# A change to a kernel

A Trainium2 kernel in raw Bass. Each change is traced through the code before it is run; then its result is given, and at the end why.

## The inputs

From the reference program:

~~~python
kernel_name = 'mk_prb_d2_jaxref_r8_0aa1d8'
~~~

The reference program's inputs, by name, type and shape:

~~~text
L0_attn_hidden_states: float32 [4, 1024, 256]
L0_attn_attention_mask: int32 [2, 512]
L0_attn_ln_g: float32 [256]
L0_attn_ln_b: float32 [256]
L0_attn_Wq: float32 [256, 256]
L0_attn_bq: float32 [256]
L0_attn_Wqa: float32 [256, 256]
L0_attn_bqa: float32 [256]
L0_attn_Wk: float32 [256, 256]
L0_attn_bk: float32 [256]
L0_attn_Wka: float32 [256, 256]
L0_attn_bka: float32 [256]
L0_attn_Wv: float32 [256, 256]
L0_attn_bv: float32 [256]
L0_ffn_lut: float32 [16]
L0_ffn_gate_idx: int32 [688, 256]
L0_ffn_up_idx: int32 [688, 256]
L0_ffn_down_idx: int32 [256, 688]
L1_attn_w_qkv: float32 [768, 256]
L1_attn_b_qkv: float32 [768]
L1_attn_w_o: float32 [256, 256]
L1_attn_b_o: float32 [256]
L1_ffn_gate_weight: float32 [8, 256]
L1_ffn_gate_w: float32 [8, 176, 256]
L1_ffn_up_w: float32 [8, 176, 256]
L1_ffn_down_w: float32 [8, 256, 176]
L1_ffn_sh_gate_w: float32 [352, 256]
L1_ffn_sh_up_w: float32 [352, 256]
L1_ffn_sh_down_w: float32 [256, 352]
~~~

## The kernel

This version passes the check below. Parts that the changes do not touch are left out, as marked.

~~~python
from contextlib import ExitStack
import concourse.bass as bass
from concourse import mybir
F32 = mybir.dt.float32
F32R = mybir.dt.float32r
BF16 = mybir.dt.bfloat16
I32 = mybir.dt.int32
ALU = mybir.AluOpType
ACT = mybir.ActivationFunctionType
AX = mybir.AxisListType
P = 128
B, S, D = 4, 1024, 256
KD = D // P
BLK = 512
NB = B * S // BLK
TT = BLK // P
NT = B * S // P
EPS = 1e-5
SCALE0 = 1.0 / D ** 0.5
F0 = 688
C0 = 6
F0C = [116] * 5 + [F0 - 5 * 116]
LUT = 16
FLAT0 = 4 * F0 + C0 * D
LC = 480
NLC = -(-FLAT0 // LC)
WQ, WK, WV, WQA, WKA = range(5)
H, HD = 16, D // 16
NX, FX, FS = 8, 176, 352
F1 = NX * FX + FS
CX = NX * FX // P
F1C = [P] * CX + [120, 120, 112]
C1 = len(F1C)
PART = 3
VW = 32
LANE = 32
def wait(eng, sem, value):
    if not isinstance(value, int) or value > 0:
        eng.wait_ge(sem, value)
def split3(pe, out, w_hi, w_lo, x_hi, x_lo, first, last):
# ... lines 41 to 57 stand in the diff
        dve.wait_ge(done, 1)
        dve.tensor_scalar(mean[:], work[:, 0, :], 0.5, None, ALU.mult).then_inc(done, 1)
        dve.wait_ge(done, 2)
        dve.scalar_tensor_tensor(work[:, 3, :], work[:, 1, :], 0.25, work[:, 1, :], ALU.mult, ALU.mult).then_inc(done, 1)
        dve.wait_ge(done, 5)
        dve.scalar_tensor_tensor(var[:], work[:, 2, :], 1.0 / D, work[:, 3, :], ALU.mult, ALU.add).then_inc(done, 1)
        dve.wait_ge(done, steps)
    return run, (done, steps)
def build(nc, a, out, stop_after=None):
    with ExitStack() as whole:
        def persistent(name, shape, dt, ctx=whole):
            return ctx.enter_context(nc.sbuf_tensor(name, shape, dt))
        def sem(name):
            return whole.enter_context(nc.semaphore(name))
        x_sb = persistent("x_sb", [P, NT, D], F32)
        ident = persistent("ident", [P, P], F32)
        mean = persistent("mean", [P, NT], F32)
        var = persistent("var", [P, NT], F32)
        rstd = persistent("rstd", [P, NT], F32)
        shift = persistent("shift", [P, NT], F32)
        stats = persistent("stats", [P, NT, 6], F32)
        pair = persistent("stat_work", [P, 4, NT], F32)
# ... lines 80 to 92 stand in the diff
            block = whole.enter_context(nc.Block())
            @block.sync
# ... lines 95 to 101 stand in the diff
    w_lo = sb("w_lo", [P, 5, KD, D], F32R)
    f_hi = sb("f_hi", [P, NLC * LC], F32R)
    f_lo = sb("f_lo", [P, NLC * LC], F32R)
    bias = sb("bias", [P, 5, KD], F32)
    rstd_h = sb("rstd_h", [P, NT], F32)
    shift_h = sb("shift_h", [P, NT], F32)
    ones = sb("ones", [P, BLK], F32)
    def gate_up(t, w, k, c):
        lo = (2 * w + k) * F0 + sum(F0C[:c])
        return t[:, lo:lo + F0C[c]]
    def down(t, c):
        return t[0:F0C[c], 4 * F0 + c * D:4 * F0 + (c + 1) * D]
    with ExitStack() as ctx:
        def st(name, shape, dt):
            return sb(name, shape, dt, ctx)
        def pb(name, shape):
            return ctx.enter_context(nc.psum_tensor(name, shape, F32))
        w_raw = st("w_raw", [P, 5, KD, D], F32)
        b_raw = st("b_raw", [P, 5, KD], F32)
        ln_g, ln_b = st("ln_g", [P, KD], F32), st("ln_b", [P, KD], F32)
        idx = st("idx", [P, NLC * LC], I32)
        lut, lut_lo = st("lut", [P, LUT], F32), st("lut_lo", [P, LUT], F32R)
        lut_hi = st("lut_hi", [P, LUT], F32R)
        d_hi, d_lo = st("d_hi", [P, LUT, P], F32R), st("d_lo", [P, LUT, P], F32R)
        mask = st("mask", [P, 4, LC], F32R)
# ... lines 127 to 167 stand in the diff
            act.wait_ge(stat_step, 3)
# ... lines 169 to 215 stand in the diff
            dve.wait_ge(stat_step, 1)
            dve.tensor_tensor(small[:, 3, :], rstd[:], rstd[:], ALU.mult).then_inc(stat_step, 1)
            dve.wait_ge(stat_step, 2)
            dve.tensor_tensor(small[:, 1, :], var[:], small[:, 3, :], ALU.mult).then_inc(stat_step, 1)
            dve.scalar_tensor_tensor(shift[:], mean[:], -1.0, rstd[:], ALU.mult, ALU.mult).then_inc(stat_step, 1)
            dve.wait_ge(root_ready, 2)
            dve.reciprocal(small[:, 0, :], small[:, 2, :]).then_inc(stat_step, 1)
            dve.wait_ge(stat_step, 5)
            dve.tensor_tensor(rstd_h[:], rstd[:], small[:, 0, :], ALU.mult).then_inc(stat_step, 1)
# ... lines 225 to 254 stand in the diff
    xt_hi, xt_lo = sb("xt_hi", [P, 2 * KD, BLK], F32R), sb("xt_lo", [P, 2 * KD, BLK], F32R)
    q_sb, e_sb, sum_sb, rc_sb = (sb(n, [P, KD, BLK]) for n in ("q_sb", "e_sb", "sum_sb", "rc_sb"))
    pool1, sum2, pool2, mixed = (sb(n, [P, KD, BLK]) for n in ("pool1", "sum2", "pool2", "mixed"))
# ... lines 258 to 260 left out
    ps = scope.enter_context(nc.psum_tensor("ps0", [P, 8, 512], F32))
    proj = ps[:, 0:2, :]
    ring = ps[:, 2:6, :]
# ... lines 264 to 274 stand in the diff
        with eng.Fori(1, B - 1) as b:
            for u in range(2):
                body(b * 2 + u, u, False)
        for u in range(2):
            body((B - 1) * 2 + u, u, u == 1)
    @block.tensor
    def _(pe):
        def transposes(m, first=False):
            for t in range(2 * KD):
# ... lines 284 to 287 left out
                for j in range(TT):
                    ins = pe.transpose(ring[:, t, j * P:(j + 1) * P], tok[:, j, k * P:(k + 1) * P], ident[:])
                ins.then_inc(xt_ps, 1)
        def projection(i, first, hi, lo):
            for c in range(KD):
                for k in range(KD):
                    o = slice(c * P, (c + 1) * P)
                    ins = split3(pe, proj[:, c, :], w_hi[:, i, k, o], w_lo[:, i, k, o], hi[:, first + k, :],
                                 lo[:, first + k, :], k == 0, k == KD - 1)
                ins.then_inc(proj_ps, 1)
        def gate_and_up(n, c):
# ... lines 299 to 302 left out
            for w in range(2):
                for k in range(KD):
                    ins = split3(pe, ring[0:F0C[c], r + w, :], gate_up(f_hi, w, k, c), gate_up(f_lo, w, k, c),
# ... lines 306 to 322 left out
        transposes(0, first=True)
# ... lines 324 to 418 left out
    def _(pool):
        def hidden_low(n, c):
            wait(pool, hid_hi_ok, n * C0 + c + 1)
            f = slice(0, F0C[c])
            pool.tensor_tensor(hid_lo[f, c % 2, :], hid[f, c % 2, :], hid_hi[f, c % 2, :],
                               ALU.subtract).then_inc(hid_lo_ok, 1)
        def body(n, u, last):
            hidden_low(n, 0)
            hidden_low(n, 1)
            for c in range(KD):
                wait(pool, exp_ok, n * 2 * KD + c + 1)
                pool.tensor_tensor(q_sb[:, c, :], q_sb[:, c, :], e_sb[:, c, :], ALU.mult).then_inc(times_ok, 1)
            hidden_low(n, 2)
            hidden_low(n, 3)
            hidden_low(n, 4)
            for c in range(KD):
                wait(pool, exp_ok, n * 2 * KD + KD + c + 1)
                pool.tensor_tensor(q_sb[:, c, :], mixed[:, c, :], e_sb[:, c, :], ALU.mult).then_inc(times_ok, 1)
            hidden_low(n, 5)
        steps(pool, body)
    @block.vector
    def _(dve):
        def once_normalised(m):
            wait(dve, xt_ps, m * 4)
            for j in range(TT):
# ... lines 444 to 449 stand in the diff
                dve.tensor_tensor(xt_lo[:, t, :], ring[:, t, :], xt_hi[:, t, :], ALU.subtract).then_inc(xt_lo_ok, 1)
        def hidden(n, c):
            wait(dve, silu_ok, n * C0 + c + 1)
            wait(dve, gu_ps, n * 2 * C0 + 2 * c + 2)
            if c >= 2:
                wait(dve, hid_lo_ok, n * C0 + c - 1)
            f = slice(0, F0C[c])
            dve.tensor_tensor(hid[f, c % 2, :], silu[f, c % 2, :], ring[f, 2 * (c % 2) + 1, :],
                              ALU.mult).then_inc(hid_ok, 1)
# ... lines 459 to 469 left out
        def weighted(n, which):
            for c in range(KD):
                k = 2 * KD * n + KD * which + c
                wait(dve, recip_ok, k + 1)
                wait(dve, times_ok, k + 1)
                dve.tensor_tensor(rc_sb[:, c, :], rc_sb[:, c, :], q_sb[:, c, :], ALU.mult).then_inc(weight_ok, 1)
# ... lines 476 to 481 stand in the diff
            for c in range(KD):
                wait(dve, chi_ok, n * 2 * KD + c + 1)
# ... lines 484 to 489 stand in the diff
            reciprocal(n, 0, 0)
            hidden(n, 2)
            reciprocal(n, 0, 1)
# ... lines 493 to 512 left out
            for c in range(KD):
                wait(dve, proj_ps, n * 5 * KD + 4 * KD + c + 1)
                wait(dve, pooled_ok, n * 2 * KD + KD + c + 1)
                dve.scalar_tensor_tensor(mixed[:, c, :], proj[:, c, :], bias[:, WV, c:c + 1], pool2[:, c, :],
                                         ALU.add, ALU.mult).then_inc(attn_ok, 1)
            for h in range(TT // 2):
                wait(dve, acc_ps, n * 2 + h + 1)
# ... lines 520 to 581 stand in the diff
        wait(act, gu_loaded, 8 * 16)
        for w in range(2):
            for k in range(KD):
                act.activation(gu_hi[:, w, k, :], gu[:, w, k, :], ACT.Copy).then_inc(hi_ok, 1)
        wait(act, dn_loaded, (1 + C1 - CX) * 16)
        for h in range(2):
            c = slice(h * C1 // 2, (h + 1) * C1 // 2)
            act.activation(dn_hi[:, c, :], dn[:, c, :], ACT.Copy).then_inc(hi_ok, 1)
# ... lines 590 to 593 left out
    def _(pool):
# ... lines 595 to 600 left out
        for t, n in ((before8, NX), (before4, NX // 2)):
            pool.affine_select(out=t[:], in_=t[:], compare_op=ALU.is_gt, fill=0.0, base=0,
                               pattern=[[0, TT], [1, n], [-1, n]], channel_multiplier=0).then_inc(masks, 1)
        for r in range(PART):
            rows = expert_of[r * LANE:(r + 1) * LANE, :]
            pool.affine_select(out=rows, in_=rows, compare_op=ALU.is_ge, fill=0.0, base=0,
                               pattern=[[1, CX * P]], channel_multiplier=-FX).then_inc(masks, 1)
            wait(pool, masks, 7 + 2 * r)
            pool.affine_select(out=rows, in_=rows, compare_op=ALU.is_ge, fill=0.0, base=FX - 1,
                               pattern=[[-1, CX * P]], channel_multiplier=FX).then_inc(masks, 1)
# ... lines 611 to 620 stand in the diff
        wait(dve, hi_ok, 1)
        dve.tensor_tensor(qkv_lo[:], qkv[:], qkv_hi[:], ALU.subtract).then_inc(lo_dve, 1)
        wait(dve, hi_ok, 2)
        dve.tensor_tensor(rt_lo[:], rt[:], rt_hi[:], ALU.subtract).then_inc(lo_dve, 1)
# ... lines 625 to 638 stand in the diff
                 rt_hi, rt_lo, expert_of, before8, before4, w_parts, bv_row, bo_row, qk_bias):
    def sb(name, shape, dt=F32):
        return scope.enter_context(nc.sbuf_tensor(name, shape, dt, side="right"))
    x_tok = sb("x_tok1", [P, TT, D])
# ... lines 643 to 665 left out
     x2_ok, out_ok, ones_ok, ident_bf_ok) = (sem(n) for n in names)
# ... lines 667 to 670 left out
    block = scope.enter_context(nc.Block())
# ... lines 672 to 821 left out
        def body(n, par, last):
            first_part(n, 0)
            first_part(n, 1)
            for c in range(2, NQK):
                second_part(n, c - 2)
                first_part(n, c)
            second_part(n, NQK - 2)
            second_part(n, NQK - 1)
            wait(act, route, n + 1)
            act.activation(score[:], logit[:], ACT.Exp).then_inc(exp_ok, 1)
            silu_of(n, 0)
            for i in range(1, C1):
                silu_of(n, i)
                hidden_high(n, i - 1)
                if i - 1 in TURN_AT and not last:
                    transposed(n + 1, 1 - par, TURN_AT.index(i - 1))
            hidden_high(n, C1 - 1)
# ... lines 839 to 850 left out
        def body(n, par, last):
            for c in range(NQK):
                wait(pool, part2, n * NQK + c + 1)
                pool.tensor_tensor(parts[:, c, 2, :], rest[:, c, :], parts[:, c, 1, :],
                                   ALU.subtract).then_inc(part3, 1)
            for i in range(C1):
                hidden_low(n, i)
            for h in range(TT // 2):
                wait(pool, x2_ok, n * 2 + h + 1)
                t = bass.ds(n * TT + 2 * h, 2)
                pool.tensor_tensor(x_sb[:, t, :], x_sb[:, t, :],
                                   bo_row[:].rearrange("p (o d) -> p o d", o=1).broadcast_to([P, 2, D]),
                                   ALU.add).then_inc(out_ok, 1)
# ... lines 864 to 866 left out
    def _(sp):
        def store(b, u, base):
            for c in range(NQK):
                wait(sp, part3, base * NQK + c + 1)
                dram = scratch["q_parts" if c < KD else "k_parts"]
                rows = slice((c % KD) * P, (c % KD + 1) * P)
                dst = dram[bass.ds(b, 1), :, rows, u * BLK:(u + 1) * BLK]
                sp.dma_start(dst.rearrange("b r p t -> p (b r) t"), parts[:, c, :, :]).then_inc(parts_out[c], 16)
            wait(sp, v_ok, base * 2 + 2)
            sp.dma_start(scratch["v"][bass.ds(base * TT, TT), :, :].rearrange("n p f -> p n f"),
                         v_sb[:].rearrange("p n h w -> p n (h w)")).then_inc(v_out, 16)
        with sp.Fori(0, B) as b:
            for u in range(S // BLK):
                store(b, u, b * (S // BLK) + u)
        wait(sp, v_out, NB * 16)
        for p in parts_out:
# ... lines 883 to 889 stand in the diff
            for j in range(TT):
                t = bass.ds(m * TT + j, 1)
                dve.tensor_scalar(x_tok[:, j, :], x_sb[:, t, :], rstd[:, t], shift[:, t], ALU.mult,
                                  ALU.add).then_inc(xtok, 1)
        def transposed_low(m, par, k):
            wait(dve, xt_hi_ok, m * KD + k + 1)
            dve.tensor_tensor(xt_lo[:, par, k, :], misc, xt_hi[:, par, k, :], ALU.subtract).then_inc(xt_lo_ok, 1)
# ... lines 897 to 906 left out
        def ranks(chain, out_rank, values, before, n, g):
            shape = [P, TT, g, g]
# ... lines 909 to 918 left out
        done = [0]
# ... lines 920 to 960 left out
        def body(n, par, last):
# ... lines 962 to 965 left out
            dve.tensor_tensor(logit[:], logits, top[:].rearrange("p (t a) -> p t a", a=1).broadcast_to([P, TT, NX]),
                              ALU.subtract).then_inc(route, 1)
            for c in range(NQK):
                wait(dve, part1, n * NQK + c + 1)
                wait(dve, part3, (n - 1) * NQK + c + 1)
                dve.scalar_tensor_tensor(rest[:, c, :], ring[:, c, :], qk_bias[:, c:c + 1], parts[:, c, 0, :],
                                         ALU.add, ALU.subtract).then_inc(rest_ok, 1)
            for h in range(2):
# ... lines 974 to 979 stand in the diff
                                  ALU.add).then_inc(v_ok, 1)
            route_groups(n)
            for i in range(C1):
# ... lines 983 to 1003 left out
HG = 4
NHG = H // HG
NG = B * NHG
KT = S // P
HALF = S // 2
STEPS = 2 * KT
UNITS = HG * KT * 2
PER_STEP = UNITS // STEPS
LEAD = 3
ROWS = 6 * HD
# ... lines 1014 to 1022 left out
    before = sum(len(TASKS[g]) for g in range(hg)) + [t[1:] for t in TASKS[hg]].index((task, arg))
    return b * PER_BATCH + before + 1 - CARRIED - (1 if isinstance(b, int) and b == B else 0)
def run_layer1_attention(nc, a, scope, sem, x_sb, ident, scratch, out):
    def sb(name, shape, dt=F32):
        return scope.enter_context(nc.sbuf_tensor(name, shape, dt))
    q_stack, k_stack = (sb(n, [P, NHG, HG, S], BF16) for n in ("q_stack", "k_stack"))
    v_cur = sb("v_cur", [P, NHG, KT, HG * VW])
    probs = sb("probs", [P, 2, HG, HALF])
    o_sb = sb("o_sb", [P, HALF])
    att = sb("att", [P, KT, D])
    at_hi, at_lo = sb("at_hi", [P, KD, HALF], F32R), sb("at_lo", [P, KD, HALF], F32R)
# ... lines 1034 to 1039 stand in the diff
    ps = scope.enter_context(nc.psum_tensor("ps2", [P, 8, 512], F32))
    scores = ps[:, 0:4, :].rearrange("p (u j) n -> p u j n", u=2)
    maxima, o_ps, spare = ps[:, 4:6, :], ps[:, 6, :], ps[:, 7, :]
    qk_in = [sem(f"at_qk_in{i}") for i in range(NHG)]
    v_in = [sem(f"at_v_in{i}") for i in range(NHG)]
    names = ("at_wo_in at_wo_hi at_wo_lo at_ones at_ident at_scores_ps at_exp at_pv at_max_ps at_reduced at_min at_o_out "
             "at_spare_ps at_spare_done at_split at_m_in at_inv at_high at_out").split()
    (wo_in, wo_hi_ok, wo_lo_ok, ones_ok, ident_ok, scores_ps, exp_ok, pv_ok, max_ps, reduced, min_ok, o_out, spare_ps,
     spare_done, split_ok, m_in, inv_ok, high_ok, out_done) = (sem(n) for n in names)
    TAIL = [(task, arg) for _, task, arg in TASKS[0][:CARRIED]]
    block = scope.enter_context(nc.Block())
# ... lines 1051 to 1056 left out
        for i, (at, task, arg) in enumerate(TASKS[hg]):
# ... lines 1058 to 1061 left out
    def max_units(b, hg, s, last):
        ahead, at = (1, s + LEAD) if s < STEPS - LEAD else (2, s + LEAD - STEPS)
# ... lines 1064 to 1069 left out
    def _(sp):
# ... lines 1071 to 1094 left out
        def body(b, last):
            for hg in range(NHG):
                g = b * NHG + hg
                if not (last and hg >= NHG - 2):
                    wait(sp, scores_ps, (g - 1) * STEPS * 2)
                    load_qk(b + (hg + 2) // NHG, (hg + 2) % NHG)
                if not (last and hg == NHG - 1):
                    wait(sp, pv_ok, (g - 2) * STEPS)
                    load_v(b + (hg + 1) // NHG, (hg + 1) % NHG)
                for s in range(STEPS):
                    for task, arg in tasks_at(b, hg, s):
                        if task == "project":
                            store(b, hg, *arg)
                        if task == "maxima":
                            turn_maxima(task_number(b, hg, task, arg), (hg + 1) % NHG)
        batches(sp, body)
        for o in range(2):
            store(B, 0, 1, o)
        sp.wait_ge(out_done, 4 * B * 16)
# ... lines 1114 to 1132 stand in the diff
                    pool.wait_ge(scores_ps, (b * NHG + hg) * STEPS * 2 + 1)
                    split_maxima(b * NHG + hg + 1)
        split_maxima(0)
        batches(pool, body)
    @block.tensor
    def _(pe):
        def score_block(b, hg, t, s, pair):
            if s == 0 and pair == 0:
# ... lines 1141 to 1144 left out
            for jj in range(2):
                j = 2 * pair + jj
                ins = pe.matmul(scores[:, pair, jj, :], k_stack[0:ROWS + PART, hg, j, kt * P:(kt + 1) * P],
# ... lines 1148 to 1154 left out
        def weighted_values(b, hg, t, s):
# ... lines 1156 to 1161 left out
            for j in range(HG):
                ins = pe.matmul(o_ps[32 * j:32 * j + VW, :], v_cur[:, hg, kt, j * VW:(j + 1) * VW],
# ... lines 1164 to 1203 left out
        for pair in range(2):
# ... lines 1205 to 1261 left out
        def body(b, last):
            for hg in range(NHG):
                g = b * NHG + hg
                for s in range(STEPS):
                    exponentials(g * STEPS + s, s)
                    if s == KT:
                        take_out(b, hg, 0)
                    if s == 0 and not (isinstance(b, int) and b == 0 and hg == 0):
                        take_out(b, hg, 1)
                    for task, arg in tasks_at(b, hg, s - 1):
                        if task == "features":
                            high(task_number(b, hg, task, arg), arg)
                        if task == "maxima":
                            maxima_out(g + 1, task_number(b, hg, task, arg))
# ... lines 1276 to 1320 left out
        def body(b, last):
            for hg in range(NHG):
                for s in range(STEPS):
                    if s == STEPS - LEAD and not (last and hg == NHG - 1):
                        whole_maxima(b * NHG + hg + 1, (hg + 1) % NHG)
                    for unit_of in max_units(b, hg, s, last):
                        reduce_block(*unit_of)
                    for task, arg in tasks_at(b, hg, s):
                        if task != "maxima":
                            spare_task(task_number(b, hg, task, arg), b, hg, task, arg)
# ... lines 1331 to 1362 left out
~~~

## The check

Each version is built for the chip and then run in the instruction-level simulator with its race detector on. The run must end, and the outputs must be finite and agree with the reference within bounds. A version can fail by a data race, a semaphore race, a deadlock, NaN or inf, wrong values, a read of memory that it has not written, or a refusal by the build. The simulator fills memory that was never written with NaN and refuses most reads of bytes that still belong to an earlier tile. The race detector takes semaphore waits and drains, with what follows from them, as order. Queue order serves between TensorE's matmuls and transposes, except in the row-tile case below; on another engine it does not order a compute instruction's write after an earlier compute instruction's read, whatever the distance. It also counts as data races, when nothing orders them, two engines on one PSUM bank and 32-partition quadrant, reads included; two matmuls from different row tiles of one tiling mode into one bank and quadrant; and two Pool instructions in which different Q7 cores both read or both write the same 16 partitions, the cores being counted from each operand's start partition. A wait on an engine's compute instruction covers its earlier compute instructions. Most reads of SBUF or PSUM bytes last written under another tensor's name are refused, padding included.

## Change 1, to the kernel above

~~~diff
--- before.py
+++ after.py
@@ -41,17 +41,12 @@
     pe.matmul(out, w_hi, x_hi, start=first, stop=False, skip_group_check=True)
     pe.matmul(out, w_lo, x_hi, start=False, stop=False, skip_group_check=True)
     return pe.matmul(out, w_hi, x_lo, start=False, stop=last, skip_group_check=True)
-def layer_norm_stats(nc, sem, x_sb, mean, var, raw, name):
-    rows_done, done = sem(f"{name}_rows_done"), sem(f"{name}_stats_done")
+def layer_norm_stats(sem, mean, var, raw, name):
+    done = sem(f"{name}_stats_done")
     stats, work = raw
     steps = 6
     def run(dve):
-        with dve.Fori(0, NB) as n:
-            for j in range(TT):
-                t = bass.ds(n * TT + j, 1)
-                dve.bn_stats(stats[:, t, :], x_sb[:, t, :]).then_inc(rows_done, 1)
         mean_e, mean_o = stats[:, :, 1], stats[:, :, 4]
-        dve.wait_ge(rows_done, NT)
         dve.tensor_tensor(work[:, 0, :], mean_e, mean_o, ALU.add).then_inc(done, 1)
         dve.tensor_tensor(work[:, 1, :], mean_e, mean_o, ALU.subtract).then_inc(done, 1)
         dve.tensor_tensor(work[:, 2, :], stats[:, :, 2], stats[:, :, 5], ALU.add).then_inc(done, 1)
@@ -80,13 +75,28 @@
         eps_col = persistent("eps_col", [P, 1], F32)
         x_loaded = sem("x_loaded")
         stored = sem("stored")
+        ahead = ExitStack()
+        raw = {n: ahead.enter_context(nc.sbuf_tensor(n, shape, F32, side="right")) for n, shape in
+               (("gu_raw", [P, 2, KD, F1]), ("qkv_raw", [P, KD, 3 * D]), ("rt_raw", [P, KD, NX]))}
+        raw_in = {n: sem(f"l1_{n}_loaded") for n in ("gu", "qkv")}
+        def load_ahead(sp):
+            qkv, rt, gu = raw["qkv_raw"], raw["rt_raw"], raw["gu_raw"]
+            sp.dma_start(qkv[:], a["w_qkv"].rearrange("(k p) o -> p k o", p=P)).then_inc(raw_in["qkv"], 16)
+            sp.dma_start(rt[:], a["router"].rearrange("(k p) o -> p k o", p=P)).then_inc(raw_in["qkv"], 16)
+            for w, (routed_w, shared_w) in enumerate((("gate_w", "sh_gate"), ("up_w", "sh_up"))):
+                for k in range(KD):
+                    rows = slice(k * P, (k + 1) * P)
+                    sp.dma_start(gu[:, w, k, 0:NX * FX].rearrange("p (n f) -> p n f", n=NX),
+                                 a[routed_w][:, rows, :].rearrange("n p f -> p n f")).then_inc(raw_in["gu"], 16)
+                    sp.dma_start(gu[:, w, k, NX * FX:F1], a[shared_w][rows, :]).then_inc(raw_in["gu"], 16)
         with ExitStack() as layer0:
             prepare_and_run_layer0(nc, a, layer0, sem, x_sb, ident, mean, var, rstd, shift, (stats, pair),
-                                   eps_col, x_loaded)
+                                   eps_col, x_loaded, load_ahead)
         if stop_after != 0:
             scratch = {n: nc.dram_tensor(n, [B, PART, D, S], BF16) for n in ("q_parts", "k_parts")}
             scratch["v"] = nc.dram_tensor("v_scratch", [NT, P, H * VW], F32)
-            run_layer1_ffn(nc, a, whole, sem, x_sb, ident, mean, var, rstd, shift, (stats, pair), eps_col, scratch)
+            run_layer1_ffn(nc, a, ahead, sem, x_sb, ident, mean, var, rstd, shift, (stats, pair), eps_col, scratch,
+                           raw, raw_in)
         if stop_after is None:
             run_layer1_attention(nc, a, whole, sem, x_sb, ident, scratch, out)
         if stop_after in (0, 1):
@@ -95,7 +105,8 @@
             def _(sp):
                 sp.dma_start(out.rearrange("b (n p) d -> p (b n) d", p=P), x_sb[:]).then_inc(stored, 16)
                 sp.wait_ge(stored, 16)
-def prepare_and_run_layer0(nc, a, scope, sem, x_sb, ident, mean, var, rstd, shift, stat_raw, eps_col, x_loaded):
+def prepare_and_run_layer0(nc, a, scope, sem, x_sb, ident, mean, var, rstd, shift, stat_raw, eps_col, x_loaded,
+                           load_ahead):
     def sb(name, shape, dt, ctx=scope):
         return ctx.enter_context(nc.sbuf_tensor(name, shape, dt))
     w_hi = sb("w_hi", [P, 5, KD, D], F32R)
@@ -127,41 +138,59 @@
         small = st("small", [P, 4, NT], F32)
         pb_bias, pb_hi, pb_lo = pb("pb_bias", [P, 512]), pb("pb_hi", [P, 2, 512]), pb("pb_lo", [P, 2, 512])
         w_loaded, small_loaded, idx_loaded = sem("w_loaded"), sem("small_loaded"), sem("idx_loaded")
+        lut_loaded, gate_loaded = sem("lut_loaded"), sem("gate_loaded")
         idx_zero, ident_ready, ident_zero = sem("idx_zero"), sem("ident_ready"), sem("ident_zero")
-        lut_split, diag_ready, mask_ready, mask_used = (sem("lut_split"), sem("diag_ready"), sem("mask_ready"),
-                                                        sem("mask_used"))
+        lut_split, diag_hi, diag_lo, mask_ready, mask_used = (sem("lut_split"), sem("diag_hi"), sem("diag_lo"),
+                                                              sem("mask_ready"), sem("mask_used"))
         weights_kept = sem("weights_kept")
         bias_ps, bias_ready, w_scaled, w_hi_ready, w_lo_ready = (sem("bias_ps"), sem("bias_ready"), sem("w_scaled"),
                                                                  sem("w_hi_ready"), sem("w_lo_ready"))
         stat_step, root_ready = sem("stat_step"), sem("root_ready")
         constants = sem("constants")
-        stats_of, stats_kept = layer_norm_stats(nc, sem, x_sb, mean, var, stat_raw, "ln0")
+        x_rows = sem("x_rows")
+        stats_of, stats_kept = layer_norm_stats(sem, mean, var, stat_raw, "ln0")
+        def lut_chunks(eng, body):
+            body(0, 0)
+            with eng.Fori(0, (NLC - 1) // 2) as m:
+                body(2 * m + 1, 1)
+                body(2 * m + 2, 0)
         block = ctx.enter_context(nc.Block())
         @block.sync
         def _(sp):
-            sp.wait_ge(idx_zero, 1)
             for w, name in enumerate(("gate_idx", "up_idx")):
                 sp.dma_start(idx[:, 2 * w * F0:2 * (w + 1) * F0].rearrange("p (k f) -> p k f", k=KD),
-                             a[name].rearrange("(k p) f -> p k f", p=P)).then_inc(idx_loaded, 16)
+                             a[name].rearrange("(k p) f -> p k f", p=P)).then_inc(idx_loaded if w else gate_loaded, 16)
+            sp.wait_ge(idx_zero, 1)
             for c in range(C0):
                 f = sum(F0C[:c])
                 sp.dma_start(down(idx, c), a["down_idx"][f:f + F0C[c], :]).then_inc(idx_loaded, 16)
             sp.dma_start(x_sb[:], a["x"].rearrange("(n p) d -> p n d", p=P)).then_inc(x_loaded, 16)
         @block.scalar
         def _(act):
-            act.dma_start(lut[:], a["lut"].rearrange("(o n) -> o n", o=1).broadcast_to([P, LUT])).then_inc(small_loaded, 16)
+            act.dma_start(lut[:], a["lut"].rearrange("(o n) -> o n", o=1).broadcast_to([P, LUT])).then_inc(lut_loaded, 16)
             act.dma_start(ln_g[:], a["ln_g"]).then_inc(small_loaded, 16)
             act.dma_start(ln_b[:], a["ln_b"]).then_inc(small_loaded, 16)
             for i, name in enumerate(("q", "k", "v", "qa", "ka")):
                 act.dma_start(w_raw[:, i, :, :], a["W" + name].rearrange("(k p) o -> p k o", p=P)).then_inc(w_loaded, 16)
                 act.dma_start(b_raw[:, i, :], a["b" + name]).then_inc(small_loaded, 16)
-            with act.Fori(0, NLC) as i:
+            act.wait_ge(lut_split, 2)
+            act.wait_ge(ident_ready, 1)
+            for j in range(LUT):
+                act.activation(d_lo[:, j, :], ident[:], ACT.Copy, scale=lut_lo[:, j:j + 1].bitcast(F32)).then_inc(diag_lo, 1)
+            def keep(i, par):
                 act.wait_ge(mask_used, i * LUT + 4 + LUT)
-                act.activation(f_hi[:, bass.ds(i * LC, LC)], pb_hi[:, 0, 0:LC], ACT.Copy).then_inc(weights_kept, 1)
-                act.activation(f_lo[:, bass.ds(i * LC, LC)], pb_lo[:, 0, 0:LC], ACT.Copy).then_inc(weights_kept, 1)
-            act.wait_ge(w_scaled, 3 * KD)
-            for i in range(5):
-                act.activation(w_hi[:, i, :, :], w_raw[:, i, :, :], ACT.Copy).then_inc(w_hi_ready, 1)
+                act.activation(f_hi[:, bass.ds(i * LC, LC)], pb_hi[:, par, 0:LC], ACT.Copy).then_inc(weights_kept, 1)
+                act.activation(f_lo[:, bass.ds(i * LC, LC)], pb_lo[:, par, 0:LC], ACT.Copy).then_inc(weights_kept, 1)
+                if isinstance(i, int):
+                    act.wait_ge(bias_ps, 3 * KD)
+                    for w in (WQ, WK, WV):
+                        for k in range(KD):
+                            act.activation(w_raw[:, w, k, :], w_raw[:, w, k, :], ACT.Copy,
+                                           scale=ln_g[:, k:k + 1]).then_inc(w_scaled, 1)
+                    act.wait_ge(w_scaled, 3 * KD)
+                    for w in range(5):
+                        act.activation(w_hi[:, w, :, :], w_raw[:, w, :, :], ACT.Copy).then_inc(w_hi_ready, 1)
+            lut_chunks(act, keep)
             act.wait_ge(*stats_kept)
             act.wait_ge(constants, 2)
             act.activation(small[:, 0, :], var[:], ACT.Sqrt, bias=eps_col[:]).then_inc(root_ready, 1)
@@ -169,47 +198,50 @@
             act.activation(small[:, 2, :], small[:, 1, :], ACT.Sqrt, bias=eps_col[:]).then_inc(root_ready, 1)
         @block.gpsimd
         def _(pool):
-            pool.memset(idx[:], 0).then_inc(idx_zero, 1)
             pool.memset(ident[:], 0.0).then_inc(ident_zero, 1)
             pool.wait_ge(ident_zero, 1)
             pool.affine_select(out=ident[:], in_=ident[:], compare_op=ALU.not_equal, fill=1.0, base=0,
                                pattern=[[-1, P]], channel_multiplier=1).then_inc(ident_ready, 1)
+            pool.memset(idx[:, 4 * F0:], 0).then_inc(idx_zero, 1)
+            for w in range(5):
+                pool.wait_ge(w_hi_ready, w + 1)
+                pool.tensor_tensor(w_lo[:, w, :, :], w_raw[:, w, :, :], w_hi[:, w, :, :],
+                                   ALU.subtract).then_inc(w_lo_ready, 1)
+            pool.wait_ge(w_lo_ready, 5)
         @block.vector
         def _(dve):
             dve.memset(ones[:], 1.0).then_inc(constants, 1)
             dve.memset(eps_col[:], EPS).then_inc(constants, 1)
-            dve.wait_ge(small_loaded, 8 * 16)
+            dve.wait_ge(lut_loaded, 16)
             dve.tensor_copy(lut_hi[:], lut[:]).then_inc(lut_split, 1)
             dve.wait_ge(lut_split, 1)
             dve.tensor_tensor(lut_lo[:], lut[:], lut_hi[:], ALU.subtract).then_inc(lut_split, 1)
             dve.wait_ge(ident_ready, 1)
-            dve.wait_ge(lut_split, 2)
-            for j in range(LUT):
-                dve.tensor_scalar(d_hi[:, j, :], ident[:], lut_hi[:, j:j + 1].bitcast(F32), None,
-                                  ALU.mult).then_inc(diag_ready, 1)
-                dve.tensor_scalar(d_lo[:, j, :], ident[:], lut_lo[:, j:j + 1].bitcast(F32), None,
-                                  ALU.mult).then_inc(diag_ready, 1)
-            dve.wait_ge(idx_loaded, (2 + C0) * 16)
-            with dve.Fori(0, NLC) as i:
+            dve.wait_ge(gate_loaded, 16)
+            def masks(i, par):
+                first = isinstance(i, int)
                 for j in range(LUT):
+                    if first:
+                        dve.tensor_scalar(d_hi[:, j, :], ident[:], lut_hi[:, j:j + 1].bitcast(F32), None,
+                                          ALU.mult).then_inc(diag_hi, 1)
                     dve.wait_ge(mask_used, i * LUT + j + 1)
                     dve.tensor_scalar(mask[:, j % 4, :], idx[:, bass.ds(i * LC, LC)], float(j), None,
                                       ALU.is_equal).then_inc(mask_ready, 1)
-            dve.wait_ge(bias_ps, 3 * KD)
-            for i in (WQ, WK, WV):
-                dve.tensor_tensor(bias[:, i, :], pb_bias[:, i * KD:(i + 1) * KD], b_raw[:, i, :],
-                                  ALU.add).then_inc(bias_ready, 1)
-            for i in (WQA, WKA):
-                dve.tensor_scalar(bias[:, i, :], b_raw[:, i, :], SCALE0, None, ALU.mult).then_inc(bias_ready, 1)
-            for i in (WQ, WK, WV):
-                for k in range(KD):
-                    dve.tensor_scalar(w_raw[:, i, k, :], w_raw[:, i, k, :], ln_g[:, k:k + 1], None,
-                                      ALU.mult).then_inc(w_scaled, 1)
-            for i in range(5):
-                dve.wait_ge(w_hi_ready, i + 1)
-                dve.tensor_tensor(w_lo[:, i, :, :], w_raw[:, i, :, :], w_hi[:, i, :, :],
-                                  ALU.subtract).then_inc(w_lo_ready, 1)
-            dve.wait_ge(x_loaded, 16)
+                    if not first and j % 4 == 3:
+                        t = bass.ds((i - 1) * TT + j // 4, 1)
+                        dve.bn_stats(stat_raw[0][:, t, :], x_sb[:, t, :]).then_inc(x_rows, 1)
+                if first:
+                    dve.wait_ge(small_loaded, 7 * 16)
+                    dve.wait_ge(bias_ps, 3 * KD)
+                    for w in (WQ, WK, WV):
+                        dve.tensor_tensor(bias[:, w, :], pb_bias[:, w * KD:(w + 1) * KD], b_raw[:, w, :],
+                                          ALU.add).then_inc(bias_ready, 1)
+                    for w in (WQA, WKA):
+                        dve.tensor_scalar(bias[:, w, :], b_raw[:, w, :], SCALE0, None, ALU.mult).then_inc(bias_ready, 1)
+                    dve.wait_ge(idx_loaded, (1 + C0) * 16)
+                    dve.wait_ge(x_loaded, 16)
+            lut_chunks(dve, masks)
+            dve.wait_ge(x_rows, NT)
             stats_of(dve)
             dve.wait_ge(root_ready, 1)
             dve.reciprocal(rstd[:], small[:, 0, :]).then_inc(stat_step, 1)
@@ -225,30 +257,35 @@
             dve.tensor_tensor(shift_h[:], shift[:], small[:, 0, :], ALU.mult).then_inc(stat_step, 1)
         @block.tensor
         def _(pe):
-            pe.wait_ge(w_loaded, 5 * 16)
-            pe.wait_ge(small_loaded, 8 * 16)
-            for i in (WQ, WK, WV):
-                for c in range(KD):
-                    for k in range(KD):
-                        ins = pe.matmul(pb_bias[:, i * KD + c:i * KD + c + 1], w_raw[:, i, k, c * P:(c + 1) * P],
-                                        ln_b[:, k:k + 1], start=(k == 0), stop=(k == KD - 1), skip_group_check=True)
-                    ins.then_inc(bias_ps, 1)
-            pe.wait_ge(diag_ready, 2 * LUT)
             pe.sem_inc(mask_used, 4)
             pe.sem_inc(weights_kept, 2)
-            with pe.Fori(0, NLC) as i:
-                pe.wait_ge(weights_kept, i * 2 + 2)
+            def look_up(i, par):
+                first = isinstance(i, int)
+                if not first:
+                    pe.wait_ge(weights_kept, i * 2)
                 for j in range(LUT):
+                    if first:
+                        pe.wait_ge(diag_hi, j + 1)
+                        pe.wait_ge(diag_lo, j + 1)
                     pe.wait_ge(mask_ready, i * LUT + j + 1)
-                    pe.matmul(pb_hi[:, 0, 0:LC], d_hi[:, j, :], mask[:, j % 4, :], start=(j == 0),
-                                   stop=(j == LUT - 1))
-                    lo = pe.matmul(pb_lo[:, 0, 0:LC], d_lo[:, j, :], mask[:, j % 4, :], start=(j == 0),
-                                   stop=(j == LUT - 1))
-                    lo.then_inc(mask_used, 1)
+                    pe.matmul(pb_hi[:, par, 0:LC], d_hi[:, j, :], mask[:, j % 4, :], start=(j == 0), stop=(j == LUT - 1))
+                    pe.matmul(pb_lo[:, par, 0:LC], d_lo[:, j, :], mask[:, j % 4, :], start=(j == 0),
+                              stop=(j == LUT - 1)).then_inc(mask_used, 1)
+                if first:
+                    pe.wait_ge(w_loaded, 5 * 16)
+                    pe.wait_ge(small_loaded, 7 * 16)
+                    for w in (WQ, WK, WV):
+                        for c in range(KD):
+                            for k in range(KD):
+                                ins = pe.matmul(pb_bias[:, w * KD + c:w * KD + c + 1], w_raw[:, w, k, c * P:(c + 1) * P],
+                                                ln_b[:, k:k + 1], start=(k == 0), stop=(k == KD - 1),
+                                                skip_group_check=True)
+                            ins.then_inc(bias_ps, 1)
+            lut_chunks(pe, look_up)
     run_layer0(nc, scope, sem, x_sb, ident, rstd, shift, rstd_h, shift_h, ones, bias, w_hi, w_lo, f_hi, f_lo,
-               gate_up, down)
+               gate_up, down, stat_raw[0], load_ahead)
 def run_layer0(nc, scope, sem, x_sb, ident, rstd, shift, rstd_h, shift_h, ones, bias, w_hi, w_lo, f_hi, f_lo,
-               gate_up, down):
+               gate_up, down, stats, load_ahead):
     def sb(name, shape, dt=F32):
         return scope.enter_context(nc.sbuf_tensor(name, shape, dt))
     x_tok, h_tok = sb("x_tok", [P, TT, D]), sb("h_tok", [P, TT, D])
@@ -264,11 +301,14 @@
     acc = ps[:, 6:8, :].rearrange("p h (j d) -> p (h j) d", d=D)
     names = ("l0_xtok l0_htok l0_xt_ps l0_xt_hi l0_xt_lo l0_proj_ps l0_q l0_chi l0_clo l0_exp l0_times l0_sum "
              "l0_recip l0_weight l0_pooled l0_mixed l0_attn l0_gu_ps l0_silu l0_hid l0_hid_hi l0_hid_lo l0_down "
-             "l0_acc_ps l0_x1").split()
+             "l0_acc_ps l0_x1 l0_stat_rows").split()
     (xtok, htok, xt_ps, xt_hi_ok, xt_lo_ok, proj_ps, q_ok, chi_ok, clo_ok, exp_ok, times_ok, sum_ok,
      recip_ok, weight_ok, pooled_ok, mixed_ok, attn_ok, gu_ps, silu_ok, hid_ok, hid_hi_ok, hid_lo_ok, down_ok,
-     acc_ps, x1_ok) = (sem(n) for n in names)
+     acc_ps, x1_ok, rows_ok) = (sem(n) for n in names)
     block = scope.enter_context(nc.Block())
+    @block.sync
+    def _(sp):
+        load_ahead(sp)
     def steps(eng, body):
         for u in range(2):
             body(u, u, False)
@@ -444,6 +484,10 @@
                 t = bass.ds(m * TT + j, 1)
                 dve.tensor_scalar(x_tok[:, j, :], x_sb[:, t, :], rstd[:, t], shift[:, t], ALU.mult,
                                   ALU.add).then_inc(xtok, 1)
+        def statistics(m):
+            for j in range(TT):
+                t = bass.ds(m * TT + j, 1)
+                dve.bn_stats(stats[:, t, :], x_sb[:, t, :]).then_inc(rows_ok, 1)
         def transposed_low(m):
             for t in range(2 * KD):
                 wait(dve, xt_hi_ok, m * 4 + t + 1)
@@ -476,6 +520,7 @@
         once_normalised(0)
         transposed_low(0)
         def body(n, u, last):
+            wait(dve, x1_ok, n * 2)
             for c in range(KD):
                 wait(dve, q_ok, n * KD + c + 1)
                 dve.tensor_copy(c_hi[:, c, :], q_sb[:, c, :]).then_inc(chi_ok, 1)
@@ -484,6 +529,8 @@
                 dve.tensor_tensor(c_lo[:, c, :], q_sb[:, c, :], c_hi[:, c, :], ALU.subtract).then_inc(clo_ok, 1)
             if not last:
                 once_normalised(n + 1)
+            if not (isinstance(n, int) and n == 0):
+                statistics(n - 1)
             hidden(n, 0)
             hidden(n, 1)
             running_sum(sum_ok, sum_sb, e_sb, [(exp_ok, n * 2 * KD)], u)
@@ -520,62 +567,55 @@
                 t = bass.ds(n * TT + 2 * h, 2)
                 dve.tensor_tensor(x_sb[:, t, :], x_sb[:, t, :], acc[:, 2 * h:2 * h + 2, :], ALU.add).then_inc(x1_ok, 1)
         steps(dve, body)
-def run_layer1_ffn(nc, a, whole, sem, x_sb, ident, mean, var, rstd, shift, stat_raw, eps_col, scratch):
+        wait(dve, x1_ok, NB * 2)
+        statistics(NB - 1)
+        wait(dve, rows_ok, NT)
+def run_layer1_ffn(nc, a, ahead, sem, x_sb, ident, mean, var, rstd, shift, stat_raw, eps_col, scratch, raw, raw_in):
     with ExitStack() as scope:
-        def right(name, shape, dt, ctx=scope):
-            return ctx.enter_context(nc.sbuf_tensor(name, shape, dt, side="right"))
-        gu_hi, gu_lo = (right(n, [P, 2, KD, F1], F32R) for n in ("gu_hi", "gu_lo"))
-        dn_hi, dn_lo = (right(n, [P, C1, D], F32R) for n in ("dn_hi", "dn_lo"))
-        qkv_hi, qkv_lo = (right(n, [P, KD, 3 * D], F32R) for n in ("qkv_hi", "qkv_lo"))
-        rt_hi, rt_lo = (right(n, [P, KD, NX], F32R) for n in ("rt_hi", "rt_lo"))
-        expert_of = right("expert_of", [3 * LANE, CX * P], BF16)
-        before8 = right("before8", [P, TT, NX, NX], BF16)
-        before4 = right("before4", [P, TT, NX // 2, NX // 2], BF16)
-        w_parts = right("w_parts", [P, TT, 3 * LANE], BF16)
-        bv_row, bo_row = right("bv_row", [P, D], F32), right("bo_row", [P, D], F32)
-        qk_bias = right("qk_bias", [P, 3 * KD], F32)
-        with ExitStack() as ctx:
-            load_layer1(nc, a, ctx, sem, x_sb, mean, var, rstd, shift, stat_raw, eps_col, gu_hi, gu_lo, dn_hi, dn_lo,
-                        qkv_hi, qkv_lo, rt_hi, rt_lo, expert_of, before8, before4, w_parts, bv_row, bo_row, qk_bias)
+        def sb(name, shape, dt, ctx=scope):
+            return ctx.enter_context(nc.sbuf_tensor(name, shape, dt))
+        gu_hi, gu_lo = (sb(n, [P, 2, KD, F1], F32R) for n in ("gu_hi", "gu_lo"))
+        dn_hi, dn_lo = (sb(n, [P, C1, D], F32R) for n in ("dn_hi", "dn_lo"))
+        qkv_hi, qkv_lo = (sb(n, [P, KD, 3 * D], F32R) for n in ("qkv_hi", "qkv_lo"))
+        rt_hi, rt_lo = (sb(n, [P, KD, NX], F32R) for n in ("rt_hi", "rt_lo"))
+        expert_of = sb("expert_of", [3 * LANE, CX * P], BF16)
+        before8 = sb("before8", [P, TT, NX, NX], BF16)
+        before4 = sb("before4", [P, TT, NX // 2, NX // 2], BF16)
+        w_parts = sb("w_parts", [P, TT, 3 * LANE], BF16)
+        bv_row, bo_row = sb("bv_row", [P, D], F32), sb("bo_row", [P, D], F32)
+        qk_bias = sb("qk_bias", [P, 3 * KD], F32)
+        with ahead:
+            load_layer1(nc, a, ahead, sem, mean, var, rstd, shift, stat_raw, eps_col, gu_hi, gu_lo, dn_hi, dn_lo,
+                        qkv_hi, qkv_lo, rt_hi, rt_lo, expert_of, before8, before4, w_parts, bv_row, bo_row, qk_bias,
+                        raw, raw_in)
         layer1_steps(nc, scope, sem, x_sb, ident, rstd, shift, scratch, gu_hi, gu_lo, dn_hi, dn_lo, qkv_hi,
                      qkv_lo, rt_hi, rt_lo, expert_of, before8, before4, w_parts, bv_row, bo_row, qk_bias)
-def load_layer1(nc, a, ctx, sem, x_sb, mean, var, rstd, shift, stat_raw, eps_col, gu_hi, gu_lo, dn_hi, dn_lo, qkv_hi,
-                qkv_lo, rt_hi, rt_lo, expert_of, before8, before4, w_parts, bv_row, bo_row, qk_bias):
+def load_layer1(nc, a, ctx, sem, mean, var, rstd, shift, stat_raw, eps_col, gu_hi, gu_lo, dn_hi, dn_lo, qkv_hi,
+                qkv_lo, rt_hi, rt_lo, expert_of, before8, before4, w_parts, bv_row, bo_row, qk_bias, raw, raw_in):
     def st(name, shape, dt=F32):
-        return ctx.enter_context(nc.sbuf_tensor(name, shape, dt))
-    gu, dn, qkv, rt = (st("gu_raw", [P, 2, KD, F1]), st("dn_raw", [P, C1, D]), st("qkv_raw", [P, KD, 3 * D]),
-                       st("rt_raw", [P, KD, NX]))
-    small = st("small1", [P, NT])
-    names = "l1_qkv_loaded l1_gu_loaded l1_dn_loaded l1_rows_loaded l1_hi l1_lo_dve l1_lo_pool l1_masks l1_root l1_rstd"
-    qkv_loaded, gu_loaded, dn_loaded, rows_loaded, hi_ok, lo_dve, lo_pool, masks, root, rstd_ok = (
-        sem(n) for n in names.split())
+        return ctx.enter_context(nc.sbuf_tensor(name, shape, dt, side="right"))
+    gu, qkv, rt = raw["gu_raw"], raw["qkv_raw"], raw["rt_raw"]
+    gu_loaded, qkv_loaded = raw_in["gu"], raw_in["qkv"]
+    dn, small = st("dn_raw", [P, C1, D]), st("small1", [P, NT])
+    names = "l1_dn_loaded l1_rows_loaded l1_hi l1_lo_dve l1_lo_pool l1_masks l1_root l1_rstd"
+    dn_loaded, rows_loaded, hi_ok, lo_dve, lo_pool, masks, root, rstd_ok = (sem(n) for n in names.split())
     dn_zero = sem("l1_dn_zero")
-    stats_of, stats_kept = layer_norm_stats(nc, sem, x_sb, mean, var, stat_raw, "ln1")
-    routed, shared = NX * FX, slice(NX * FX, F1)
+    stats_of, stats_kept = layer_norm_stats(sem, mean, var, stat_raw, "ln1")
     block = ctx.enter_context(nc.Block())
-    pieces = [(qkv, qkv_hi, qkv_lo, qkv_loaded, 2), (rt, rt_hi, rt_lo, qkv_loaded, 2)]
     @block.sync
     def _(sp):
-        sp.dma_start(qkv[:], a["w_qkv"].rearrange("(k p) o -> p k o", p=P)).then_inc(qkv_loaded, 16)
-        sp.dma_start(rt[:], a["router"].rearrange("(k p) o -> p k o", p=P)).then_inc(qkv_loaded, 16)
-        for w, (routed_w, shared_w) in enumerate((("gate_w", "sh_gate"), ("up_w", "sh_up"))):
-            for k in range(KD):
-                rows = slice(k * P, (k + 1) * P)
-                sp.dma_start(gu[:, w, k, 0:routed].rearrange("p (n f) -> p n f", n=NX),
-                             a[routed_w][:, rows, :].rearrange("n p f -> p n f")).then_inc(gu_loaded, 16)
-                sp.dma_start(gu[:, w, k, shared], a[shared_w][rows, :]).then_inc(gu_loaded, 16)
+        sp.dma_start(bv_row[:], a["b_qkv_row"][2 * D:3 * D].rearrange("(o n) -> o n", o=1)
+                      .broadcast_to([P, D])).then_inc(rows_loaded, 16)
+        sp.dma_start(bo_row[:], a["b_o"].rearrange("(o n) -> o n", o=1).broadcast_to([P, D])).then_inc(rows_loaded, 16)
+        sp.dma_start(qk_bias[:], a["b_qkv"]).then_inc(rows_loaded, 16)
+        sp.dma_start(dn[:, 0:CX, :], a["down_w"].rearrange("n f d -> (n f) d").rearrange("(c p) d -> p c d", p=P)
+                      ).then_inc(dn_loaded, 16)
+        wait(sp, dn_zero, 1)
+        for c in range(CX, C1):
+            f = sum(F1C[CX:c])
+            sp.dma_start(dn[0:F1C[c], c, :], a["sh_down"][f:f + F1C[c], :]).then_inc(dn_loaded, 16)
     @block.scalar
     def _(act):
-        act.dma_start(bv_row[:], a["b_qkv_row"][2 * D:3 * D].rearrange("(o n) -> o n", o=1)
-                      .broadcast_to([P, D])).then_inc(rows_loaded, 16)
-        act.dma_start(bo_row[:], a["b_o"].rearrange("(o n) -> o n", o=1).broadcast_to([P, D])).then_inc(rows_loaded, 16)
-        act.dma_start(qk_bias[:], a["b_qkv"]).then_inc(rows_loaded, 16)
-        act.dma_start(dn[:, 0:CX, :], a["down_w"].rearrange("n f d -> (n f) d").rearrange("(c p) d -> p c d", p=P)
-                      ).then_inc(dn_loaded, 16)
-        wait(act, dn_zero, 1)
-        for c in range(CX, C1):
-            f = sum(F1C[CX:c])
-            act.dma_start(dn[0:F1C[c], c, :], a["sh_down"][f:f + F1C[c], :]).then_inc(dn_loaded, 16)
         wait(act, qkv_loaded, 32)
         act.activation(qkv_hi[:], qkv[:], ACT.Copy).then_inc(hi_ok, 1)
         act.activation(rt_hi[:], rt[:], ACT.Copy).then_inc(hi_ok, 1)
@@ -611,10 +651,7 @@
         wait(pool, masks, 12)
         wait(pool, hi_ok, 6)
         pool.tensor_tensor(gu_lo[:, 1, 1, :], gu[:, 1, 1, :], gu_hi[:, 1, 1, :], ALU.subtract).then_inc(lo_pool, 1)
-        wait(pool, hi_ok, 8)
-        c = slice(C1 // 2, C1)
-        pool.tensor_tensor(dn_lo[:, c, :], dn[:, c, :], dn_hi[:, c, :], ALU.subtract).then_inc(lo_pool, 1)
-        wait(pool, lo_pool, 2)
+        wait(pool, lo_pool, 1)
     @block.vector
     def _(dve):
         stats_of(dve)
@@ -625,14 +662,15 @@
         for i, (w, k) in enumerate(((0, 0), (0, 1), (1, 0))):
             wait(dve, hi_ok, 3 + i)
             dve.tensor_tensor(gu_lo[:, w, k, :], gu[:, w, k, :], gu_hi[:, w, k, :], ALU.subtract).then_inc(lo_dve, 1)
-        wait(dve, hi_ok, 7)
-        c = slice(0, C1 // 2)
-        dve.tensor_tensor(dn_lo[:, c, :], dn[:, c, :], dn_hi[:, c, :], ALU.subtract).then_inc(lo_dve, 1)
+        for h in range(2):
+            c = slice(h * C1 // 2, (h + 1) * C1 // 2)
+            wait(dve, hi_ok, 7 + h)
+            dve.tensor_tensor(dn_lo[:, c, :], dn[:, c, :], dn_hi[:, c, :], ALU.subtract).then_inc(lo_dve, 1)
         wait(dve, root, 1)
         dve.reciprocal(rstd[:], small[:]).then_inc(rstd_ok, 1)
         wait(dve, rstd_ok, 1)
         dve.scalar_tensor_tensor(shift[:], mean[:], -1.0, rstd[:], ALU.mult, ALU.mult).then_inc(rstd_ok, 1)
-        wait(dve, lo_dve, 6)
+        wait(dve, lo_dve, 7)
         wait(dve, rstd_ok, 2)
 ORDER1 = list(range(CX, C1)) + list(range(CX))
 def layer1_steps(nc, scope, sem, x_sb, ident, rstd, shift, scratch, gu_hi, gu_lo, dn_hi, dn_lo, qkv_hi, qkv_lo,
@@ -883,7 +921,6 @@
             wait(sp, p, NB * 16)
     @block.vector
     def _(dve):
-        wait(dve, ones_ok, 2)
         dve.tensor_copy(ident_bf[:], ident[:]).then_inc(ident_bf_ok, 1)
         def normalised(m):
             wait(dve, xt_ps, m * KD)
@@ -974,6 +1011,7 @@
                 wait(dve, v_ps, n * 2 + h + 1)
                 src = ring[:, h, :].rearrange("p (t h d) -> p t h d", t=2, h=H)
                 if h == 0:
+                    wait(dve, ones_ok, 2)
                     wait(dve, v_out, n * 16)
                 dve.tensor_tensor(v_sb[:, 2 * h:2 * h + 2, :, 0:HD], src,
                                   bv_row[:].rearrange("p (o h d) -> p o h d", o=1, h=H).broadcast_to([P, 2, H, HD]),
@@ -1034,6 +1072,7 @@
     wo, wo_hi, wo_lo = sb("wo", [P, KD, D]), sb("wo_hi", [P, KD, D], F32R), sb("wo_lo", [P, KD, D], F32R)
     inv = sb("inv", [P, 4, HG])
     half_max, neg_max, m_rest = sb("half_max", [P, 2, UNITS]), sb("neg_max", [P, UNITS // 2]), sb("m_rest", [P, 2, UNITS // 2])
+    zeros, zeros_ok = sb("zeros", [P, UNITS // 2]), sem("at_zeros")
     m_parts = sb("m_parts", [P, PART, UNITS // 2], BF16)
     m_rows = sb("m_rows", [PART * UNITS // 2, P], BF16)
     ident_b = sb("ident_b", [P, P], BF16)
@@ -1114,19 +1153,21 @@
     @block.gpsimd
     def _(pool):
         pool.memset(k_stack[ROWS:P, :, :, :], 1.0).then_inc(ones_ok, 1)
+        pool.memset(zeros[:], 0.0).then_inc(zeros_ok, 1)
         pool.wait_ge(ones_ok, 1)
+        pool.wait_ge(zeros_ok, 1)
         in_split = sem("at_in_split")
         def split_maxima(g):
             pool.wait_ge(min_ok, g + 1)
-            pool.tensor_copy(m_parts[:, 0, :], neg_max[:]).then_inc(in_split, 1)
+            pool.tensor_tensor(m_parts[:, 0, :], neg_max[:], zeros[:], ALU.add).then_inc(in_split, 1)
             pool.wait_ge(in_split, g * 4 + 1)
             pool.tensor_tensor(m_rest[:, 0, :], neg_max[:], m_parts[:, 0, :], ALU.subtract).then_inc(in_split, 1)
             pool.wait_ge(in_split, g * 4 + 2)
-            pool.tensor_copy(m_parts[:, 1, :], m_rest[:, 0, :]).then_inc(in_split, 1)
+            pool.tensor_tensor(m_parts[:, 1, :], m_rest[:, 0, :], zeros[:], ALU.add).then_inc(in_split, 1)
             pool.wait_ge(in_split, g * 4 + 3)
             pool.tensor_tensor(m_rest[:, 1, :], m_rest[:, 0, :], m_parts[:, 1, :], ALU.subtract).then_inc(in_split, 1)
             pool.wait_ge(in_split, g * 4 + 4)
-            pool.tensor_copy(m_parts[:, 2, :], m_rest[:, 1, :]).then_inc(split_ok, 1)
+            pool.tensor_tensor(m_parts[:, 2, :], m_rest[:, 1, :], zeros[:], ALU.add).then_inc(split_ok, 1)
         def body(b, last):
             for hg in range(NHG):
                 if not (last and hg == NHG - 1):
~~~

### Trace

1. Hunks in order.
- `layer_norm_stats` loses its `bn_stats` loop and `rows_done`.
- `build`: `gu_raw`, `qkv_raw`, `rt_raw` allocated on the right before layer 0; `load_ahead` fills them.
- Preparation: new semaphores `lut_loaded`, `gate_loaded`, `diag_hi`, `diag_lo`, `x_rows`; `lut_chunks`; `pb_hi`/`pb_lo` bank by `par`; `d_lo` and the `ln_g` scaling move to ACT; `w_lo` to Pool; memset of `idx` narrowed; `bn_stats` inside the mask loop; bias matmuls after chunk 0.
- `run_layer0`: SP runs `load_ahead`; `statistics` and `rows_ok` on DVE.
- `run_layer1_ffn`/`load_layer1`: sides swapped, DMAs moved from ACT to SP, second `dn_lo` half from Pool to DVE, counts 1 and 7.
- `ones_ok` wait moved in `layer1_steps`.
- Attention: `zeros`; three Pool copies become adds.

2. Chunks. FLAT0 = 2752 + 1536 = 4288, NLC = 9, `idx` has 4320 columns. `lut_chunks` gives i=0 (par 0), then m=0..3: (1,1),(2,0) up to (7,1),(8,0). All nine chunks run, par = i mod 2.

3. Writers of `idx`. Gate DMA: columns 0:1376, up DMA: 1376:2752, both on 128 partitions. The memset covers 2752:4320, disjoint from them; the down DMAs follow `sp.wait_ge(idx_zero, 1)`. Chunk 0 reads 0:480 after `gate_loaded` 16. Chunks 1 to 8 follow `idx_loaded` at (1+6)·16 = 112, the full total, which also carries the memset through SP. Every column is written before it is read.

4. DMA counts. `small_loaded` now has `ln_g`, `ln_b` and five biases: 112 = 7·16. The old 8·16 included `lut`, now alone on `lut_loaded`. All waits are at full totals.

5. `d_hi`, `d_lo`. DVE reads `lut_hi` as a scalar after its own `lut_split` 1 wait and `ident_ready`. ACT waits `lut_split` 2 and `ident_ready` before reading `lut_lo` as a [P,1] fp32 scale. `d_lo` is F32R written by a Copy activation, the same output form as `f_hi`. PE waits `diag_hi` and `diag_lo` at j+1. Ordered. Whether the builder accepts a pointer `scale` with `ACT.Copy` is not stated; the Trainium skill, ScalarE: Activation LUTs, describes scale as an immediate or a per-partition pointer for ACTIVATE.

6. Mask ring. `mask_used` starts at 4. Mask g = 16i+j waits for g+1: g=0..3 pass on the initial 4; g=4 needs 5, the `pb_lo` matmul of g=0, the last reader of slot 0; g=143 needs 144, matmul 139, slot 3. The wait covers the earlier `pb_hi` matmul too.

7. PSUM banks. `weights_kept` starts at 2 and keep(i) raises it to 2i+4. Chunk 1 waits 2 and writes the unused bank 1. Chunk 2 waits 4: keep(0) has finished with bank 0. Chunk 8 waits 16: keep(6) done, bank 0. Meanwhile keep(7) reads bank 1. keep(i) waits 16i+20, the end of chunk i. Does the bulk `sem_inc` of 2 make the wait for 2 ambiguous? It is issued on PE before any matmul, and ACT's increments follow `mask_used` 20, so they come later. Each chunk opens with `start=(j == 0)` in a bank of its own. `pb_bias` is a separate bank, read by DVE after `bias_ps` 6.

8. In-place scaling of `w_raw`. PE's bias matmuls read the unscaled weights; ACT waits `bias_ps` 6 before overwriting. That wait also brings `w_loaded` 80 and `small_loaded` 112 through PE, covering `ln_g` and the slices WQA, WKA. `w_scaled` 6 precedes the `w_hi` copies; Pool waits `w_hi_ready` w+1 and reads `w_raw` after it. All Pool operands start at partition 0, so each core keeps its own 16 partitions.

9. Cycle search. PE chunk 0 needs only DVE's `d_hi` and first 16 masks and ACT's `d_lo`. The bias matmuls need DMAs only. DVE waits `bias_ps` after mask 15. PE chunk 1 needs DVE past that point, which holds once PE has done the bias. PE chunk 2 needs keep(0), whose increments come before ACT's `bias_ps` wait. No loop of waits forms.

10. First statistics. t = 4(i−1) + j//4 for j = 3, 7, 11, 15: i=1 gives 0..3, i=8 gives 28..31; 32 increments equal NT. `x_loaded` is waited at the end of chunk 0; `x_rows` 32 precedes `stats_of`.

11. Layer 0 statistics. Body n ends with two adds into tiles 4n..4n+3, so `x1_ok` reaches 2n+2. Body n opens with `wait(dve, x1_ok, n * 2)`: n=1 waits 2 and `statistics(0)` reads tiles 0..3; n=7 waits 14 and reads 24..27. After the loop, 16 precedes `statistics(7)`, and `rows_ok` totals 32. The adds of body n write other tiles than `statistics(n − 1)` reads. The earlier readers of `stats` lie in the preparation block, behind `done`. The ln1 `stats_of` runs after `rows_ok` 32.

12. Early loads. The raw tensors are fresh right-side space, written only by `load_ahead`. Counts: qkv 32, gu 8·16, matching ACT's waits in `load_layer1`; DVE and Pool read them after `hi_ok`. `ahead` closes after `load_layer1`, in stack order, before the right-side tiles of `layer1_steps`. `dn_loaded`: 1+3 DMAs, 64; the `dn_zero` producer and `rows_loaded` waiter are left out. `lo_dve` counts 2+3+2 = 7; `lo_pool` counts 1.

13. SBUF per partition, preparation. New raw: 28160 + 6144 + 64 = 34368. Persistent: 32768+512+512+768+512+4 ≈ 35100. Layer 0 scope: 20480 + 34560 + 2048 + about 300 ≈ 57400. Stage: 10240+17280+16384+7680+about 800 ≈ 52400. Sum ≈ 179300, far under about 213000 (208 KiB usable by the Trainium skill, SBUF — State Buffer).

14. SBUF, layer 0 steps. 34368 + 35100 + 57400 = 126900, plus `x_tok`/`h_tok` 8192, `xt` 16384, eight tiles 32768: 184200. Lines 258 to 260 are left out; by use they hold `c_hi`, `c_lo`, `silu`, `hid`, `hid_hi`, `hid_lo`, each indexed with two slots of 512 fp32, 4096 bytes: 24576, sum ≈ 208800 against about 212800. The margin is about 4 KiB and the left-out lines prevent an exact sum. In layer 1 the same tensors coexist as before, only on swapped sides.

15. Moved `ones_ok` wait. It now stands before the `v_sb` write at h=0, after which SP's store waits `v_ok`. Which buffers `ones_ok` guards is left out; an earlier DVE access to a memset tile cannot be checked, and none is among the printed lines.

16. `zeros`. Memset on Pool, then `zeros_ok` 1 before the first `split_maxima`. Shape UNITS//2 = 32 matches `neg_max`. Adding 0 with a BF16 output gives the rounded value that the copy gave. Does the new memset clash with its neighbour on `k_stack[96:128]`? Different tensors, both writes. The stated rule concerns different cores on the same 16 partitions: the first uses cores 0–1 for partitions 96–127, the second cores 6–7 there. If the rule applies regardless of tensor, this unordered pair is a race; read as a rule on shared bytes, it is not. The `ident_b` producer is left out. This stays the main open doubt.

17. Weighing. No certain fault emerged. Possible ones, by order met: a build refusal for space or the pointer scale, then a race report on the two memsets. The riskiest new access with a closing line is the double-banked PSUM write, closed by `pe.wait_ge(weights_kept, i * 2)`. The forecast is a pass.

Verdict before the run: it passes the check (chance of passing: 62 in 100).

### Result

The version failed with a data race.

~~~text
RaceCondition: Serialization hazard (Pool instruction with Q7 core 0 writing SBUF partitions 96-111 then Pool instruction with Q7 core 6 writing SBUF partitions 96-111): the earlier instruction is Pool instruction #270 and engine Pool is only synchronized with Pool instructions through #269 when the current instruction issues; two Q7 cores both reading, or both writing, the same 16 SBUF partitions at the same time can corrupt data and hang the Pool engine (seen on trn2 hardware). Make the Pool engine wait for the earlier instruction's completion before it issues the current one.
Earlier instruction:
I-9219 :  PL Memset out=[dt.bfloat16@k_stack_set+1572864:[[16384, 32], [1, 16384]]] mode=Const constant=16256  update:S[at_ones]++1
Current instruction:
I-9220 :  PL Memset out=[dt.float32@zeros_set:[[32, 128], [1, 32]]] mode=Const constant=0  update:S[at_zeros]++1
~~~

## Trying a fix

Step 16 describes this pair: I-9219 sets `k_stack[ROWS:P]` from partition 96, so core 0 writes 96-111, and I-9220 sets `zeros` from partition 0, so core 6 writes them. Pool is synchronized only through #269. The wait on `ones_ok` must come between the memsets.

~~~diff
--- before.py
+++ after.py
@@ -1154,6 +1154,6 @@
     def _(pool):
         pool.memset(k_stack[ROWS:P, :, :, :], 1.0).then_inc(ones_ok, 1)
+        pool.wait_ge(ones_ok, 1)
         pool.memset(zeros[:], 0.0).then_inc(zeros_ok, 1)
-        pool.wait_ge(ones_ok, 1)
         pool.wait_ge(zeros_ok, 1)
         in_split = sem("at_in_split")
~~~

With `ones_ok` 1 waited first, I-9219 is complete before I-9220 issues, and `zeros_ok` 1 still precedes every add. No count, tile or semaphore changes, and the awaited memset depends on no later instruction, so no cycle arises. The other printed Pool work of the change starts at partition 0. What remains is a fault in the attention that this one hid, such as in the three adds; that risk is modest. Chance of passing: 88 in 100.

The patched version passed the check.

The run confirms the cure, though not on a chip: the two memsets are now ordered and all of the change is kept. Only their possible overlap is given up. "The wait on `ones_ok` must come between the memsets" is too strict: with the memsets swapped, a `zeros_ok` wait between them would also order them. The printed code shows no second place to mend.

## Why change 1 failed

The rule that decides the case comes from the check: two Pool instructions in which different Q7 cores both write the same 16 partitions must be ordered, whatever the tensors. In the kernel before the change, `pool.wait_ge(ones_ok, 1)` directly followed the `k_stack` memset and protected whatever Pool did next. The Trainium skill, GPSIMD Engine Reference, confirms that consecutive Pool instructions are no barrier between cores.

On a chip. The hazard of two cores on the same 16 partitions is real on trn2. This kernel was not run on one.

The trace in hindsight. Step 16 found the pair and the cores, then hedged: "read as a rule on shared bytes, it is not." The check's wording names only cores and partitions, with no condition on bytes or tensors. The diff also shows the new memset placed above `pool.wait_ge(ones_ok, 1)`. Step 17 should have ranked this as certain instead of "No certain fault emerged."

The code behind the other doubts, space and the pointer `scale`, is unchanged in the patched version, which builds and passes, so neither was a fault. Step 14's margin of about 4 KiB rested on left-out lines and was marked so.

To carry over. When a Pool instruction is inserted and no order separates it from another Pool instruction whose operand starts at another partition, map cores to 16-partition groups from each start partition. If different cores both write or both read one group, the check requires that the earlier one is complete before the later one issues, by a semaphore wait, a drain or what follows from them, even for different tensors.
